# A change to a kernel

A Trainium2 kernel in raw Bass. Each change is traced through the code before it is run; then its result is given, and at the end why.

## The inputs

The reference program's inputs, by name, type and shape:

~~~text
x: float32 [4, 256, 256]
ctx_1024: float32 [4, 256, 128]
g_xattn: float32 [1]
g_ffn: float32 [1]
L0_xattn_in_proj_w: float32 [256, 128]
L0_xattn_conv_w: float32 [256, 4]
L0_xattn_conv_b: float32 [256]
L0_xattn_x_proj_w: float32 [40, 256]
L0_xattn_dt_proj_w: float32 [256, 8]
L0_xattn_dt_proj_b: float32 [256]
L0_xattn_A_log: float32 [256, 16]
L0_xattn_D: float32 [256]
L0_ffn_gate_w: float32 [256, 8]
L0_ffn_gate_b: float32 [8]
L0_ffn_expert_w: float32 [8, 256, 256]
L0_ffn_expert_b: float32 [8, 256]
~~~

## The kernel

This version passes the check below. Parts that the changes do not touch are left out, as marked.

~~~python
from contextlib import ExitStack
import concourse.bass as bass
from concourse import mybir
F32 = mybir.dt.float32
BF16 = mybir.dt.bfloat16
U32 = mybir.dt.uint32
ALU = mybir.AluOpType
ACT = mybir.ActivationFunctionType
P = 128
NB = 4
L = 256
DC = 4
DI = 256
DM = 128
NS = 16
DR = 8
NE = 8
H = DI // P
STRIP = 32
NJ = P // STRIP
GC = P // NS
NK = STRIP // GC
SB = H * NK
STEPS = NB * SB
NT = L // P
XD = DR + 2 * P
BANK = 512
JB = BANK // L
NU = NJ // JB
PARTS = 3
EPS = 1e-5
RESET = 1.0e30
A_LEAST = 1e-27
PAIR = 2
UNITS = NT * NE
WORK = 2
PE_AHEAD = 2
ACT_AHEAD = 2
DA_RING = 4
DU_RING = 3
RING = 7
DIRECT = 2
SUM_LAG = 2
COLS = {}
_at = 0
for _name, _n in (("conv_w", H * DC), ("conv_b", H), ("dt_b", H), ("a_log", H * NK * NJ), ("d", H), ("g", 2),
                  ("gate_b", NE), ("gate_w", 2 * NE), ("iota", NE), ("power", NB * H)):
    COLS[_name] = slice(_at, _at + _n)
    _at += _n
NCOLS = _at
FIRST = (("dt_lo", 0), ("b_rep", 0), ("dt0", 0), ("dt1", 0), ("c_rep", 0), ("dt_lo", 1), ("b_rep", 1))
PREPARE = (("dt_lo", -26), ("b_rep", -25), ("c_rep", -24), ("dt0", -22), ("dt1", -22), ("soft", -20), ("delta", -19),
           ("high", -18), ("rest", -17), ("mid", -12), ("low", -9))
PREPARE_1 = (("c_rep", 0), ("dt0", 0), ("dt1", 0), ("soft", 0), ("delta", 3), ("high", 4), ("rest", 5), ("mid", 7),
             ("low", 8))
Z_AT = (("z_exp", 6), ("z", 13))
FINISH = (("gate", 3), ("yt", 4), ("residual", 4), ("normalize", 6), ("xt", 7), ("logits", 9), ("choose", 9))
UNITS_FROM = 10
UNITS_IN = 13
FINISH_LAG = 4
AHEAD = (("yt", 3), ("residual", 1), ("normalize", 2), ("xt", 0), ("logits", 1), ("choose", 1))
def bank_of(b, unit):
    return NU * SB * (b + 1) + UNITS_FROM + unit * UNITS_IN // UNITS
def summed_late(b, tile):
    return bank_of(b, tile * NE + NE - 1) + FINISH_LAG >= NU * STEPS
def extra(b, unit):
    tile, e = divmod(unit, NE)
    late = summed_late(b, tile)
    return {NE // 2 - 1: [("fold_late" if late else "fold", b, tile)],
            NE - 1: [("combine" if late else "sum", b, tile)]}.get(e, [])
def schedule():
    banks = NU * SB
    last = NB * banks
    at = [[] for _ in range(last + 1)]
    for b in range(NB):
        for name, bank in Z_AT:
            at[banks * b + bank].append((name, b))
    for b in range(1, NB):
        for name, bank in PREPARE_1 if b == 1 else PREPARE:
            at[(0 if b == 1 else banks * b) + bank].append((name, b))
    left = []
    for b in range(NB - 1):
        for name, bank in FINISH:
            at[banks * (b + 1) + bank].append((name, b))
        for unit in range(UNITS):
            here = [("expert", b, unit)] + extra(b, unit)
            bank = bank_of(b, unit)
            if bank < last:
                at[bank] += here
            else:
                left += here
        for tile in range(NT):
            if not summed_late(b, tile):
                at[bank_of(b, tile * NE + NE - 1) + FINISH_LAG].append(("finish", b, tile))
    b = NB - 1
    tail = at[last]
    tail.append(("gate", b))
    for name, ahead in AHEAD:
        tail += left[:ahead] + [(name, b)]
        left = left[ahead:]
    tail += left
    for unit in range(UNITS):
        tail += [("expert", b, unit)] + extra(b, unit)
    return at
SCHEDULE = schedule()
def flamingo_block(nc, ctxt, inpt, xpt, dtwt, vecs, ident_in, pick_in, gather_in, direct_in, x_in, ew_in, eb_in, out):
    es = ExitStack()
    with es:
        def sb(name, shape, dt=F32):
            return es.enter_context(nc.sbuf_tensor(name, shape, dt))
        def pb(name, shape):
            return es.enter_context(nc.psum_tensor(name, shape, F32))
        def sem(name):
            return es.enter_context(nc.semaphore(name))
        turn = nc.dram_tensor("turn", (NB, PARTS, 2, H, P, L), BF16).ap()
        ctx = sb("ctx", [P, NB * L])
        w_in = sb("w_in", [P, DI])
        w_xp = sb("w_xp", [P, H, XD])
        w_dt = sb("w_dt", [DR, DI])
        vec = sb("vec", [P, NCOLS])
        ident = sb("ident", [P, P])
        spread = sb("spread", [PARTS * STRIP, NK, P], BF16)
        gather = sb("gather", [P, NK, STRIP])
        direct = sb("direct", [P, DIRECT, NJ, P])
        xs = sb("xs", [P, NB, H, L])
# ... lines 126 to 133 left out
        stats = sb("stats", [P, NB * H, 6])
# ... lines 135 to 140 left out
        eb_rest = sb("eb_rest", [P, NE * DI // P])
        eb_rows = sb("eb_rows", [P, NE * DI], BF16)
        ones = sb("ones", [P, P], BF16)
        conv = sb("conv", [P, H, NB * L])
        u = sb("u", [P, NB, H, L])
        dt_lo = sb("dt_lo", [DR, 2, L])
        b_rep = sb("b_rep", [P, 3, L])
        c_rep = sb("c_rep", [P, 3, L])
# ... lines 149 to 157 left out
        stack = sb("stack", [PARTS * STRIP, 2, 2, H * NJ, L], BF16)
        da = sb("da", [P, DA_RING, BANK])
        state = sb("state", [P, RING, NJ * L])
        yz = ctx[:, 0:H * L].rearrange("p (h l) -> p h l", h=H)
        skip = sb("skip", [P, H, P])
        x1 = sb("x1", [P, NB, NT, DI])
        stats2 = sb("stats2", [P, NB, NT, 6])
# ... lines 165 to 171 left out
        logits = sb("logits", [P, NT, NE])
# ... lines 173 to 179 left out
        delta_ps = pb("delta_ps", [P, 2, BANK])
        du_ps = pb("du_ps", [P, DU_RING, BANK])
        y_ps = pb("y_ps", [P, H, L])
        work = pb("work", [P, WORK, BANK])
        ld_ctx = [sem(f"ld_ctx{q}") for q in range(NB // PAIR)]
        ld_w, ld_xp, ld_vec, ld_sel, ld_x = sem("ld_w"), sem("ld_xp"), sem("ld_vec"), sem("ld_sel"), sem("ld_x")
        ld_direct = sem("ld_direct")
        ld_eb, ld_ew, eb_moved = sem("ld_eb"), sem("ld_ew"), sem("eb_moved")
        turned_out = [sem(f"turned_out{part}") for part in range(PARTS)]
        turned_in = [sem(f"turned_in{n}") for n in range(H + NB - 1)]
        stored = sem("stored")
        ones_made, eb_split, eb_cleared = sem("ones_made"), sem("eb_split"), sem("eb_cleared")
        z_vars, z_rstd, z_bias = sem("z_vars"), sem("z_rstd"), sem("z_bias")
        z_normed, z_exped, z_lned = sem("z_normed"), sem("z_exped"), sem("z_lned")
        z_sigmoid, z_gated = sem("z_sigmoid"), sem("z_gated")
        tanh_done, a_exped, a_made = sem("tanh_done"), sem("a_exped"), sem("a_made")
        in_ready, tap_done, conv_done = sem("in_ready"), sem("tap_done"), sem("conv_done")
        u_done = sem("u_done")
        sp_abs_done, sp_exped, sp_lned = sem("sp_abs_done"), sem("sp_exped"), sem("sp_lned")
        vals_done, high_done, rest_done, mid_done, low_done = (
            sem("vals_done"), sem("high_done"), sem("rest_done"), sem("mid_done"), sem("low_done"))
        work_ready = sem("work_ready")
# ... lines 202 to 204 left out
        scanned, scaled, summed = sem("scanned"), sem("scaled"), sem("summed")
# ... lines 206 to 208 left out
        masks_done, res_done = sem("masks_done"), sem("res_done")
        sum_step, experts_summed = sem("sum_step"), sem("experts_summed")
        dve_step, skip_made = sem("dve_step"), sem("skip_made")
        def in_bank(q, h):
            return (delta_ps[:, 0, :], delta_ps[:, 1, :], du_ps[:, 0, :], du_ps[:, 1, :])[q * H + h]
        def v(name, i=None):
            s = vec[:, COLS[name]]
            return s if i is None else s[:, i:i + 1]
# ... lines 217 to 219 left out
        def enlist(*item):
            order[item] = len(order)
        for task in all_tasks:
            kind, b = task[0], task[1]
            if kind in ("dt_lo", "b_rep", "c_rep", "dt0", "dt1"):
                enlist(kind, b)
            elif kind == "yt":
                for t in range(NT):
                    enlist("yt", b, t)
            elif kind == "xt":
# ... lines 230 to 235 left out
        def open_slot(pe, *item):
            k = order[item]
            if k >= WORK:
                pe.wait_ge(work_free[k % WORK], k // WORK)
            return work[:, k % WORK, 0:L]
        def await_slot(eng, *item):
            eng.wait_ge(work_ready, order[item] + 1)
            return work[:, order[item] % WORK, 0:L]
        def await_read(eng, *item):
            k = order[item]
            eng.wait_ge(work_free[k % WORK], k // WORK + 1)
        def free_of(*item):
            return work_free[order[item] % WORK]
        def halves_of(b):
            return [slice(h, h + 1) for h in range(H)] if b == 0 else [slice(0, H)]
        def parcels(b, n=None):
            return (0 if b == 0 else H + b - 1) + (len(halves_of(b)) if n is None else n + 1)
        def relu_of(b, t, first, end):
            return relus[:, (b * NT + t) % 2, first * DI:end * DI]
        block = es.enter_context(nc.Block())
        @block.sync
        def _(sp):
            sp.dma_start(w_in[:], inpt).then_inc(ld_w, 16)
            for q in range(NB // PAIR):
                cols = slice(q * PAIR * L, (q + 1) * PAIR * L)
                sp.dma_start(ctx[:, cols], ctxt[:, cols]).then_inc(ld_ctx[q], 16)
            sp.dma_start(w_xp[:], xpt).then_inc(ld_xp, 16)
            sp.dma_start(w_dt[:], dtwt).then_inc(ld_xp, 16)
            sp.dma_start(spread[:], pick_in).then_inc(ld_sel, 16)
            sp.dma_start(gather[:], gather_in).then_inc(ld_sel, 16)
            sp.dma_start(direct[:], direct_in).then_inc(ld_direct, 16)
            sp.dma_start(ident[:], ident_in).then_inc(ld_sel, 16)
            def turn_parts(b):
                if b >= 2:
                    sp.wait_ge(delta_ready, NU * SB * (b - 1))
                    sp.wait_ge(du_ready, NU * SB * (b - 1))
                for n, hs in enumerate(halves_of(b)):
                    for part, done in enumerate((high_done, mid_done, low_done)):
                        sp.wait_ge(done, parcels(b, n))
                        sp.dma_start(turn[b, part, :, hs].rearrange("v h p l -> p v h l"),
                                     parts[:, b % 2, part, :, hs]).then_inc(turned_out[part], 16)
                        if part:
                            gather_part(b, n, hs, part - 1)
                    gather_part(b, n, hs, PARTS - 1)
            def gather_part(b, n, hs, part):
                sp.wait_ge(turned_out[part], 16 * parcels(b, n))
                for which in range(2):
                    source = turn[b, part, which, hs].rearrange("h (j c) l -> c (h j) l", c=STRIP)
                    groups = slice(hs.start * NJ, hs.stop * NJ)
                    sp.dma_start(stack[part * STRIP:(part + 1) * STRIP, b % 2, which, groups],
                                 source).then_inc(turned_in[parcels(b, n) - 1], 16)
            def store(b, t):
                sp.wait_ge(res_done, b * NT + t + 1)
                sp.dma_start(out[b, t * P:(t + 1) * P, :], x1[:, b, t, :]).then_inc(stored, 16)
            turn_parts(0)
            sp.dma_start(ew[:], ew_in).then_inc(ld_ew, 16)
            sp.wait_ge(eb_split, 5)
            sp.wait_ge(eb_cleared, 1)
            for part in range(PARTS):
                sp.dma_start(eb_rows[part:part + 1, :], ebp[:, part, :]).then_inc(eb_moved, 16)
            for tasks in SCHEDULE:
                for task in tasks:
                    if task[0] == "low":
                        turn_parts(task[1])
                    if task[0] in ("combine", "finish"):
                        store(task[1], task[2])
            for arrived in turned_in:
                sp.wait_ge(arrived, 16 * PARTS * 2)
            sp.wait_ge(stored, 16 * NB * NT)
        @block.gpsimd
        def _(pool):
# ... lines 307 to 331 left out
            def low(b, n=0):
                hs = halves_of(b)[n]
                pool.wait_ge(mid_done, parcels(b, n))
                if b >= 2:
                    pool.wait_ge(turned_out[2], 16 * parcels(b - 2))
                nc.gpsimd.tensor_tensor(parts[:, b % 2, 2, :, hs], vals_rest[:, :, hs], parts[:, b % 2, 1, :, hs],
                                        ALU.subtract).then_inc(low_done, 1)
# ... lines 339 to 361 left out
            def fold(b, t):
                for e in (NE // 2 - 2, NE // 2 - 1):
                    await_read(pool, "expert", b, t * NE + e)
                nc.gpsimd.tensor_tensor(relu_of(b, t, 0, 2), relu_of(b, t, 0, 2), relu_of(b, t, 2, 4),
                                        ALU.add).then_inc(sum_step, 1)
# ... lines 367 to 383 left out
            def scale_states(i):
                b = i // SB
                pool.wait_ge(scanned, NU * (i + 1))
                c_wide = c_rep[:, b % 3, :].rearrange("p (a l) -> p a l", a=1).broadcast_to([P, NJ, L])
                strips = state[:, i % RING, :].rearrange("p (j l) -> p j l", j=NJ)
                nc.gpsimd.tensor_tensor(strips, strips, c_wide,
                                        ALU.mult).then_inc(scaled, 1)
# ... lines 391 to 402 left out
        @block.scalar
        def _(act):
            act.dma_start(vec[:], vecs).then_inc(ld_vec, 16)
            act.dma_start(xs[:], x_in.rearrange("b (h p) l -> p (b h) l", p=P)).then_inc(ld_x, 16)
            act.dma_start(eb[:], eb_in).then_inc(ld_eb, 16)
            nc.scalar.preload_act_table_set("silu_and_others")
            act.wait_ge(ld_vec, 16)
            nc.scalar.activation(tanh_g[:], v("g"), ACT.Tanh).then_inc(tanh_done, 1)
            for q in range(NB // PAIR):
                for h in range(H):
                    act.wait_ge(in_ready, H * q + h + 1)
                    nc.scalar.activation(conv[:, h, q * PAIR * L:(q + 1) * PAIR * L], in_bank(q, h), ACT.Identity,
                                         bias=v("conv_b", h), scale=v("conv_w", h * DC + DC - 1)).then_inc(tap_done, 1)
            def exp_delta(m):
                act.wait_ge(delta_ready, m + 1)
                if m >= DA_RING:
                    act.wait_ge(scanned, m - DA_RING + 1)
                for j in range(JB):
                    at = m % (NU * SB) * JB + j
                    cols = slice(j * L, (j + 1) * L)
                    ins = nc.scalar.activation(da[:, m % DA_RING, cols], delta_ps[:, m % 2, cols], ACT.Exp,
                                               scale=a_neg[:, at:at + 1])
                ins.then_inc(da_ready, 1)
            def activate_u(b):
                act.wait_ge(conv_done, H * (b // PAIR + 1))
                nc.scalar.activation(u[:, b], conv[:, :, b * L:(b + 1) * L], ACT.Silu).then_inc(u_done, 1)
            def exp_z(b):
                act.wait_ge(z_bias, 1)
                if b:
                    act.wait_ge(z_gated, b)
                if b >= 2:
                    act.wait_ge(yz_done, b - 1)
                for h in range(H):
                    t = b * H + h
                    ins = nc.scalar.activation(z_norm[:, h, :], xs[:, b, h, :], ACT.Identity, scale=rstd[:, t:t + 1],
                                               bias=neg_mean_rstd[:, t:t + 1])
                ins.then_inc(z_normed, 1)
                act.wait_ge(z_normed, b + 1)
                nc.scalar.activation(gate_z[:, b % 2], z_norm[:], ACT.Exp, scale=-1.0).then_inc(z_exped, 1)
                act.wait_ge(z_exped, b + 1)
                nc.scalar.activation(gate_z[:, b % 2], gate_z[:, b % 2], ACT.Ln, bias=1.0).then_inc(z_lned, 1)
                act.wait_ge(z_lned, b + 1)
                nc.scalar.activation(gate_z[:, b % 2], gate_z[:, b % 2], ACT.Exp, scale=-1.0).then_inc(z_sigmoid, 1)
            def copy_dt_lo(b):
                ps = await_slot(act, "dt_lo", b)
                nc.scalar.activation(dt_lo[:, b % 2, :], ps[0:DR, :], ACT.Copy).then_inc(free_of("dt_lo", b), 1)
            def copy_rep(name, rep, b):
                if b >= 3:
                    act.wait_ge(dbu_done, NU * SB * (b - 2))
                    act.wait_ge(scaled, SB * (b - 2))
                ps = await_slot(act, name, b)
                nc.scalar.activation(rep[:, b % 3, :], ps, ACT.Copy).then_inc(free_of(name, b), 1)
            def soften(h, b):
                ps = await_slot(act, f"dt{h}", b)
                if b:
                    act.wait_ge(vals_done, parcels(b - 1))
                nc.scalar.activation(sp_abs[:, h, :], ps, ACT.Abs, bias=v("dt_b", h)).then_inc(sp_abs_done, 1)
                nc.scalar.activation(sp_relu[:, h, :], ps, ACT.Relu, bias=v("dt_b", h)).then_inc(
                    free_of(f"dt{h}", b), 1)
            def soft(b):
                for n, hs in enumerate(halves_of(b)):
                    soften_exp(b, n, hs)
            def soften_exp(b, n, hs):
                act.wait_ge(sp_abs_done, H * b + hs.stop)
                nc.scalar.activation(sp_exp[:, hs], sp_abs[:, hs], ACT.Exp, scale=-1.0).then_inc(sp_exped, 1)
                act.wait_ge(sp_exped, parcels(b, n))
                nc.scalar.activation(sp_ln[:, hs], sp_exp[:, hs], ACT.Ln, bias=1.0).then_inc(sp_lned, 1)
            def high(b, n=0):
                hs = halves_of(b)[n]
                act.wait_ge(vals_done, parcels(b, n))
                if b >= 2:
                    act.wait_ge(turned_out[0], 16 * parcels(b - 2))
                nc.scalar.activation(parts[:, b % 2, 0, :, hs], vals[:, :, hs], ACT.Copy).then_inc(high_done, 1)
            def mid(b, n=0):
                hs = halves_of(b)[n]
                act.wait_ge(rest_done, parcels(b, n))
                if b >= 2:
                    act.wait_ge(turned_out[1], 16 * parcels(b - 2))
                nc.scalar.activation(parts[:, b % 2, 1, :, hs], vals_rest[:, :, hs], ACT.Copy).then_inc(mid_done, 1)
            def normalize(b):
                act.wait_ge(x1_bias, b + 1)
                for t in range(NT):
                    if b:
                        await_read(act, "xt", b - 1, t)
                    nc.scalar.activation(xn[:, t, :], x1[:, b, t, :], ACT.Identity, scale=rstd2[:, b, t:t + 1],
                                         bias=bias2[:, b, t:t + 1]).then_inc(xn_done, 1)
            def copy_xnt(b):
                for t in range(NT):
                    ps = await_slot(act, "xt", b, t)
                    nc.scalar.activation(xnt[:, b, t], ps.rearrange("p (k c) -> p k c", k=2), ACT.Copy).then_inc(
                        free_of("xt", b, t), 1)
# ... lines 494 to 499 left out
                ps = await_slot(act, "expert", b, unit)
                nc.scalar.activation(relus[:, tile % 2, e * DI:(e + 1) * DI], ps, ACT.Relu,
                                     scale=mask[:, b, unit // NE, e:e + 1]).then_inc(free_of("expert", b, unit), 1)
            run = {"z_exp": exp_z, "dt_lo": copy_dt_lo,
                   "b_rep": lambda b: copy_rep("b_rep", b_rep, b), "c_rep": lambda b: copy_rep("c_rep", c_rep, b),
                   "dt0": lambda b: soften(0, b), "dt1": lambda b: soften(1, b), "soft": soft, "high": high,
                   "mid": mid, "normalize": normalize, "xt": copy_xnt, "expert": expert}
            activate_u(0)
            activate_u(1)
            run["dt_lo"](0)
            run["b_rep"](0)
            act.wait_ge(ld_sel, 48)
            for h in range(H):
                nc.scalar.activation(skip[:, h, :], ident[:], ACT.Copy, scale=v("d", h)).then_inc(skip_made, 1)
            activate_u(2)
            activate_u(3)
            nc.scalar.preload_act_table_set("natural_log_exp_and_others")
            nc.scalar.activation(a_exp[:], v("a_log"), ACT.Exp).then_inc(a_exped, 1)
            for n, hs in enumerate(halves_of(0)):
                run[f"dt{n}"](0)
                soften_exp(0, n, hs)
            for name in ("c_rep",):
                run[name](0)
            act.wait_ge(a_made, 1)
            high(0, 0)
            run["dt_lo"](1)
            mid(0, 0)
            high(0, 1)
            exp_delta(0)
            run["b_rep"](1)
            mid(0, 1)
            for m in range(1, ACT_AHEAD):
                exp_delta(m)
            for i in range(STEPS):
                for n in range(NU):
                    if NU * i + n + ACT_AHEAD < NU * STEPS:
# ... lines 536 to 543 left out
        def _(dve):
            steps = [0]
            def link(ins):
                steps[0] += 1
                ins.then_inc(dve_step, 1)
                dve.wait_ge(dve_step, steps[0])
            def convolve(q):
                cols = slice(q * PAIR * L, (q + 1) * PAIR * L)
                step_of = [0] * H
                for lag in range(1, DC):
                    for h in range(H):
                        ps = in_bank(q, h).rearrange("p (b l) -> p b l", b=PAIR)
                        acc = conv[:, h, cols].rearrange("p (b l) -> p b l", b=PAIR)
                        if lag == 1:
                            dve.wait_ge(tap_done, H * q + h + 1)
                        else:
                            dve.wait_ge(dve_step, step_of[h])
                        ins = nc.vector.scalar_tensor_tensor(
                            out=acc[:, :, lag:], in0=ps[:, :, :L - lag], scalar=v("conv_w", h * DC + DC - 1 - lag),
                            in1=acc[:, :, lag:], op0=ALU.mult, op1=ALU.add)
                        if lag < DC - 1:
                            steps[0] += 1
                            step_of[h] = steps[0]
                            ins.then_inc(dve_step, 1)
                        else:
                            ins.then_inc(conv_done, 1)
            def gate_of_z(b):
                dve.wait_ge(z_sigmoid, b + 1)
                nc.vector.tensor_tensor(gate_z[:, b % 2], z_norm[:], gate_z[:, b % 2], ALU.mult).then_inc(z_gated, 1)
            def delta(b):
                for n, hs in enumerate(halves_of(b)):
                    dve.wait_ge(sp_exped, parcels(b, n))
                    link(nc.vector.tensor_scalar(sp_rest[:, hs], sp_exp[:, hs], 1.0, -1.0, ALU.add, ALU.add))
                    link(nc.vector.tensor_tensor(sp_fix[:, hs], sp_exp[:, hs], sp_rest[:, hs], ALU.subtract))
                    dve.wait_ge(sp_lned, parcels(b, n))
                    link(nc.vector.tensor_tensor(sp_rest[:, hs], sp_ln[:, hs], sp_fix[:, hs], ALU.add))
                    if b:
                        dve.wait_ge(rest_done, parcels(b - 1))
                    if b == 1:
                        dve.wait_ge(delta_ready, NU * DIRECT)
                    link(nc.vector.tensor_tensor(vals[:, 0, hs], sp_relu[:, hs], sp_rest[:, hs], ALU.add))
                    dve.wait_ge(u_done, b + 1)
                    link(nc.vector.tensor_tensor(vals[:, 1, hs], vals[:, 0, hs], u[:, b, hs], ALU.mult))
                    nc.vector.memset(vals[:, 0, hs, 0:1], RESET).then_inc(vals_done, 1)
            def make_dbu(m):
                b = m // (NU * SB)
                dve.wait_ge(du_ready, m + 1)
                if m % (NU * SB) == 0:
                    await_read(dve, "b_rep", b)
                b_wide = b_rep[:, b % 3, :].rearrange("p (a l) -> p a l", a=1).broadcast_to([P, JB, L])
                bank = du_ps[:, m % DU_RING, :].rearrange("p (j l) -> p j l", j=JB)
                nc.vector.tensor_tensor(bank, bank, b_wide, ALU.mult).then_inc(dbu_done, 1)
# ... lines 596 to 604 left out
            def gate(b):
                dve.wait_ge(summed, (b + 1) * SB)
                dve.wait_ge(z_gated, b + 1)
                nc.vector.tensor_tensor(yz[:], y_ps[:], gate_z[:, b % 2], ALU.mult).then_inc(yz_done, 1)
# ... lines 609 to 633 left out
            def fold_late(b, t):
                for e in (NE // 2 - 2, NE // 2 - 1):
                    await_read(dve, "expert", b, t * NE + e)
                link(nc.vector.tensor_tensor(relu_of(b, t, 0, 2), relu_of(b, t, 0, 2), relu_of(b, t, 2, 4), ALU.add))
            def finish(b, t):
                dve.wait_ge(experts_summed, b * NT + t + 1)
                nc.vector.scalar_tensor_tensor(out=x1[:, b, t, :], in0=relu_of(b, t, 0, 1),
                                               scalar=half_tanh[:, 0:1], in1=x1[:, b, t, :], op0=ALU.mult,
                                               op1=ALU.add).then_inc(res_done, 1)
            def combine(b, t):
                def relu(first, end):
                    return relu_of(b, t, first, end)
                def onto_x1(e):
                    return nc.vector.scalar_tensor_tensor(out=x1[:, b, t, :], in0=relu(e, e + 1),
                                                          scalar=half_tanh[:, 0:1], in1=x1[:, b, t, :],
                                                          op0=ALU.mult, op1=ALU.add)
# ... lines 650 to 655 left out
                link(onto_x1(0))
                await_read(dve, "expert", b, t * NE + NE - 1)
                onto_x1(NE - 1).then_inc(res_done, 1)
            run = {"z": gate_of_z, "delta": delta, "gate": gate, "residual": residual,
                   "choose": choose, "fold_late": fold_late, "finish": finish, "combine": combine}
            convolve(0)
            convolve(1)
            dve.wait_ge(ld_x, 16)
            for t in range(NB * H):
                last = nc.vector.bn_stats(stats[:, t, :], xs[:, t // H, t % H, :])
            link(last)
            for t in range(NB * H):
                last = nc.vector.bn_aggr(moments[:, t, :], stats[:, t, :])
            link(last)
# ... lines 670 to 672 left out
            nc.vector.tensor_scalar(a_neg[:], a_exp[:], A_LEAST, -1.0, ALU.max, ALU.mult).then_inc(a_made, 1)
            dve.wait_ge(tanh_done, 1)
            link(nc.vector.tensor_scalar(half_tanh[:], tanh_g[:, 1:2], 0.5, None, ALU.mult))
            delta(0)
            make_dbu(0)
            for i in range(STEPS):
                for n in range(NU):
                    if NU * i + n + 1 < NU * STEPS:
                        make_dbu(NU * i + n + 1)
# ... lines 682 to 694 left out
                    run[task[0]](*task[1:])
        @block.tensor
        def _(pe):
            pe.wait_ge(ld_w, 16)
            for q in range(NB // PAIR):
                pe.wait_ge(ld_ctx[q], 16)
                for h in range(H):
                    nc.tensor.matmul(in_bank(q, h), w_in[:, h * P:(h + 1) * P],
                                     ctx[:, q * PAIR * L:(q + 1) * PAIR * L], start=True,
                                     stop=True).then_inc(in_ready, 1)
            def project_u(name, cols, b):
                pe.wait_ge(u_done, b + 1)
                ps = open_slot(pe, name, b)
                for h in range(H):
                    ins = nc.tensor.matmul(ps[0:cols.stop - cols.start, :], w_xp[:, h, cols], u[:, b, h, :],
                                           start=(h == 0), stop=(h == H - 1))
                ins.then_inc(work_ready, 1)
            def project_dt(h, b):
                await_read(pe, "dt_lo", b)
                ps = open_slot(pe, f"dt{h}", b)
                nc.tensor.matmul(ps, w_dt[:, h * P:(h + 1) * P], dt_lo[:, b % 2, :], start=True,
                                 stop=True).then_inc(work_ready, 1)
# ... lines 717 to 728 left out
            def spread_unit(m):
                b = m // (NU * SB)
                if m == 0:
                    pe.wait_ge(ld_direct, 16)
                    pe.wait_ge(conv_done, H * NB // PAIR)
                    pe.wait_ge(vals_done, 1)
                if m == NU * DIRECT:
                    pe.wait_ge(ld_sel, 48)
# ... lines 737 to 796 left out
            run = {"dt_lo": lambda b: project_u("dt_lo", slice(0, DR), b),
                   "b_rep": lambda b: project_u("b_rep", slice(DR, DR + P), b),
                   "c_rep": lambda b: project_u("c_rep", slice(DR + P, DR + 2 * P), b),
                   "dt0": lambda b: project_dt(0, b), "dt1": lambda b: project_dt(1, b),
                   "yt": turn_y, "xt": turn_xn, "logits": choose, "expert": expert}
            pe.wait_ge(ld_xp, 32)
            for name, b in FIRST:
                run[name](b)
# ... lines 805 to 820 left out
def kernel(x, ctx_1024, g_xattn, g_ffn, L0_xattn_in_proj_w, L0_xattn_conv_w, L0_xattn_conv_b, L0_xattn_x_proj_w,
# ... lines 822 to 827 left out
    def halves(a):
        a = np.asarray(a).reshape(H, P, -1)
        return a.transpose(1, 0, 2).reshape(P, -1)
    def rows(a):
        return np.broadcast_to(np.asarray(a).reshape(1, -1), (P, np.asarray(a).size))
    a_log = np.asarray(L0_xattn_A_log).reshape(H, NJ, NK, GC, NS).transpose(3, 4, 0, 2, 1).reshape(P, H * NK * NJ)
    vecs = np.concatenate([
        halves(L0_xattn_conv_w), halves(L0_xattn_conv_b), halves(L0_xattn_dt_proj_b), a_log, halves(L0_xattn_D),
        rows(g_xattn), rows(g_ffn), rows(L0_ffn_gate_b), halves(L0_ffn_gate_w),
        rows(np.arange(NE, dtype=np.float32)), rows(np.full(NB * H, -0.5, np.float32))], axis=1)
    choice = np.zeros((STRIP, NK, GC, NS), np.float32)
# ... lines 839 to 843 left out
    xp = np.concatenate([xp[:DR], np.tile(xp[DR:DR + NS], (GC, 1)), np.tile(xp[DR + NS:], (GC, 1))], axis=0)
    arrays = {
        "ctxt": np.asarray(ctx_1024).transpose(2, 0, 1).reshape(DM, NB * L),
        "inpt": np.asarray(L0_xattn_in_proj_w).T,
        "xpt": xp.T.reshape(H, P, XD).transpose(1, 0, 2),
        "dtwt": np.asarray(L0_xattn_dt_proj_w).T,
        "vecs": vecs,
        "ident_in": np.eye(P, dtype=np.float32),
        "pick_in": np.tile(choice, (PARTS, 1, 1)).astype(ml_dtypes.bfloat16),
# ... lines 853 to 861 left out
    aps = {k: nc.dram_tensor(k, a.shape, mybir.dt.from_np(a.dtype), kind="ExternalInput").ap()
           for k, a in arrays.items()}
    out = nc.dram_tensor("out", (NB, L, DI), F32, kind="ExternalOutput").ap()
# ... lines 865 to 867 left out
~~~

## The check

Each version is built for the chip and then run in the instruction-level simulator with its race detector on. The run must end, and the outputs must be finite and agree with the reference within bounds. A version can fail by a data race, a semaphore race, a deadlock, NaN or inf, wrong values, a read of memory that it has not written, or a refusal by the build. The simulator fills memory that was never written with NaN and refuses most reads of bytes that still belong to an earlier tile.

## Change 1, to the kernel above

~~~diff
--- before.py
+++ after.py
@@ -39,20 +39,22 @@
 DA_RING = 4
 DU_RING = 3
 RING = 7
-DIRECT = 2
+DIRECT = 3
 SUM_LAG = 2
+WARM = 34
 COLS = {}
 _at = 0
-for _name, _n in (("conv_w", H * DC), ("conv_b", H), ("dt_b", H), ("a_log", H * NK * NJ), ("d", H), ("g", 2),
+for _name, _n in (("conv_b", H), ("dt_b", H), ("a_log", H * NK * NJ), ("d", H), ("g", 2),
                   ("gate_b", NE), ("gate_w", 2 * NE), ("iota", NE), ("power", NB * H)):
     COLS[_name] = slice(_at, _at + _n)
     _at += _n
 NCOLS = _at
-FIRST = (("dt_lo", 0), ("b_rep", 0), ("dt0", 0), ("dt1", 0), ("c_rep", 0), ("dt_lo", 1), ("b_rep", 1))
-PREPARE = (("dt_lo", -26), ("b_rep", -25), ("c_rep", -24), ("dt0", -22), ("dt1", -22), ("soft", -20), ("delta", -19),
-           ("high", -18), ("rest", -17), ("mid", -12), ("low", -9))
-PREPARE_1 = (("c_rep", 0), ("dt0", 0), ("dt1", 0), ("soft", 0), ("delta", 3), ("high", 4), ("rest", 5), ("mid", 7),
-             ("low", 8))
+FIRST = (("dt_lo", 0), ("dt0", 0), ("dt1", 0), ("b_rep", 0))
+PREPARE = (("dt_lo", -20), ("b_rep", -19), ("c_rep", -18), ("dt0", -18), ("dt1", -18), ("soft", -16), ("delta", -15),
+           ("high", -14), ("rest", -13), ("mid", -10), ("low", -8))
+PREPARE_1 = (("dt_lo", 3), ("b_rep", 3), ("c_rep", 4), ("dt0", 4), ("dt1", 4), ("soft", 5), ("delta", 6), ("high", 7),
+             ("rest", 7), ("mid", 9), ("low", 9))
+INPUT = {1: ((0, 0), 1, 2), 2: ((6, 7), 8, 9), 3: ((10, 11), 12, 13)}
 Z_AT = (("z_exp", 6), ("z", 13))
 FINISH = (("gate", 3), ("yt", 4), ("residual", 4), ("normalize", 6), ("xt", 7), ("logits", 9), ("choose", 9))
 UNITS_FROM = 10
@@ -75,6 +77,12 @@
     for b in range(NB):
         for name, bank in Z_AT:
             at[banks * b + bank].append((name, b))
+    at[0].append(("c_rep", 0))
+    for b, (halves, sigmoid, activate) in INPUT.items():
+        for h, bank in enumerate(halves):
+            at[bank].append(("in", b, h))
+        at[sigmoid].append(("sigmoid", b))
+        at[activate].append(("u", b))
     for b in range(1, NB):
         for name, bank in PREPARE_1 if b == 1 else PREPARE:
             at[(0 if b == 1 else banks * b) + bank].append((name, b))
@@ -103,7 +111,7 @@
         tail += [("expert", b, unit)] + extra(b, unit)
     return at
 SCHEDULE = schedule()
-def flamingo_block(nc, ctxt, inpt, xpt, dtwt, vecs, ident_in, pick_in, gather_in, direct_in, x_in, ew_in, eb_in, out):
+def flamingo_block(nc, ctxt, inpt, xpt, dtwt, vecs, ident_in, pick_in, gather_in, direct_in, x_in, ew_in, eb_in, taps_in, out):
     es = ExitStack()
     with es:
         def sb(name, shape, dt=F32):
@@ -115,6 +123,8 @@
         turn = nc.dram_tensor("turn", (NB, PARTS, 2, H, P, L), BF16).ap()
         ctx = sb("ctx", [P, NB * L])
         w_in = sb("w_in", [P, DI])
+        taps = sb("taps", [P, DC, DI])
+        w_tap = sb("w_tap", [P, DC, DI])
         w_xp = sb("w_xp", [P, H, XD])
         w_dt = sb("w_dt", [DR, DI])
         vec = sb("vec", [P, NCOLS])
@@ -141,7 +151,8 @@
         eb_rest = sb("eb_rest", [P, NE * DI // P])
         eb_rows = sb("eb_rows", [P, NE * DI], BF16)
         ones = sb("ones", [P, P], BF16)
-        conv = sb("conv", [P, H, NB * L])
+        minus_cb = sb("minus_cb", [P, H])
+        sig = sb("sig", [P, H, L])
         u = sb("u", [P, NB, H, L])
         dt_lo = sb("dt_lo", [DR, 2, L])
         b_rep = sb("b_rep", [P, 3, L])
@@ -158,7 +169,7 @@
         stack = sb("stack", [PARTS * STRIP, 2, 2, H * NJ, L], BF16)
         da = sb("da", [P, DA_RING, BANK])
         state = sb("state", [P, RING, NJ * L])
-        yz = ctx[:, 0:H * L].rearrange("p (h l) -> p h l", h=H)
+        yz = sb("yz", [P, H, L])
         skip = sb("skip", [P, H, P])
         x1 = sb("x1", [P, NB, NT, DI])
         stats2 = sb("stats2", [P, NB, NT, 6])
@@ -181,8 +192,9 @@
         du_ps = pb("du_ps", [P, DU_RING, BANK])
         y_ps = pb("y_ps", [P, H, L])
         work = pb("work", [P, WORK, BANK])
-        ld_ctx = [sem(f"ld_ctx{q}") for q in range(NB // PAIR)]
-        ld_w, ld_xp, ld_vec, ld_sel, ld_x = sem("ld_w"), sem("ld_xp"), sem("ld_vec"), sem("ld_sel"), sem("ld_x")
+        ld_ctx = [sem(f"ld_ctx{q}") for q in range(2)]
+        ld_taps = [sem(f"ld_taps{tap}") for tap in range(DC)]
+        ld_w, ld_xp, ld_vec, ld_sel, ld_x = sem("ld_w"), sem("ld_xp"), sem("ld_vec"), sem("ld_sel"), [sem(f"ld_x{q}") for q in range(2)]
         ld_direct = sem("ld_direct")
         ld_eb, ld_ew, eb_moved = sem("ld_eb"), sem("ld_ew"), sem("eb_moved")
         turned_out = [sem(f"turned_out{part}") for part in range(PARTS)]
@@ -193,8 +205,8 @@
         z_normed, z_exped, z_lned = sem("z_normed"), sem("z_exped"), sem("z_lned")
         z_sigmoid, z_gated = sem("z_sigmoid"), sem("z_gated")
         tanh_done, a_exped, a_made = sem("tanh_done"), sem("a_exped"), sem("a_made")
-        in_ready, tap_done, conv_done = sem("in_ready"), sem("tap_done"), sem("conv_done")
-        u_done = sem("u_done")
+        tap_scaled, in_ready, u_first = sem("tap_scaled"), sem("in_ready"), sem("u_first")
+        cb_made, sig_exped, sig_lned, sig_done = sem("cb_made"), sem("sig_exped"), sem("sig_lned"), sem("sig_done")
         sp_abs_done, sp_exped, sp_lned = sem("sp_abs_done"), sem("sp_exped"), sem("sp_lned")
         vals_done, high_done, rest_done, mid_done, low_done = (
             sem("vals_done"), sem("high_done"), sem("rest_done"), sem("mid_done"), sem("low_done"))
@@ -209,8 +221,6 @@
         masks_done, res_done = sem("masks_done"), sem("res_done")
         sum_step, experts_summed = sem("sum_step"), sem("experts_summed")
         dve_step, skip_made = sem("dve_step"), sem("skip_made")
-        def in_bank(q, h):
-            return (delta_ps[:, 0, :], delta_ps[:, 1, :], du_ps[:, 0, :], du_ps[:, 1, :])[q * H + h]
         def v(name, i=None):
             s = vec[:, COLS[name]]
             return s if i is None else s[:, i:i + 1]
@@ -223,6 +233,8 @@
             kind, b = task[0], task[1]
             if kind in ("dt_lo", "b_rep", "c_rep", "dt0", "dt1"):
                 enlist(kind, b)
+            elif kind == "in":
+                enlist(*task)
             elif kind == "yt":
                 for t in range(NT):
                     enlist("yt", b, t)
@@ -246,6 +258,12 @@
             eng.wait_ge(work_free[k % WORK], k // WORK + 1)
         def free_of(*item):
             return work_free[order[item] % WORK]
+        def await_u(eng, b):
+            if b:
+                for h in range(H):
+                    await_read(eng, "in", b, h)
+            else:
+                eng.wait_ge(u_first, H)
         def halves_of(b):
             return [slice(h, h + 1) for h in range(H)] if b == 0 else [slice(0, H)]
         def parcels(b, n=None):
@@ -256,14 +274,16 @@
         @block.sync
         def _(sp):
             sp.dma_start(w_in[:], inpt).then_inc(ld_w, 16)
-            for q in range(NB // PAIR):
-                cols = slice(q * PAIR * L, (q + 1) * PAIR * L)
-                sp.dma_start(ctx[:, cols], ctxt[:, cols]).then_inc(ld_ctx[q], 16)
+            for tap in reversed(range(DC)):
+                sp.dma_start(taps[:, tap, :], taps_in[tap:tap + 1, :].broadcast_to([P, DI])).then_inc(ld_taps[tap], 16)
+                if tap == DC - 1:
+                    sp.dma_start(ctx[:, 0:L], ctxt[:, 0:L]).then_inc(ld_ctx[0], 16)
             sp.dma_start(w_xp[:], xpt).then_inc(ld_xp, 16)
             sp.dma_start(w_dt[:], dtwt).then_inc(ld_xp, 16)
+            sp.dma_start(direct[:], direct_in).then_inc(ld_direct, 16)
+            sp.dma_start(ctx[:, L:], ctxt[:, L:]).then_inc(ld_ctx[1], 16)
             sp.dma_start(spread[:], pick_in).then_inc(ld_sel, 16)
             sp.dma_start(gather[:], gather_in).then_inc(ld_sel, 16)
-            sp.dma_start(direct[:], direct_in).then_inc(ld_direct, 16)
             sp.dma_start(ident[:], ident_in).then_inc(ld_sel, 16)
             def turn_parts(b):
                 if b >= 2:
@@ -384,6 +404,8 @@
             def scale_states(i):
                 b = i // SB
                 pool.wait_ge(scanned, NU * (i + 1))
+                if i % SB == 0:
+                    await_read(pool, "c_rep", b)
                 c_wide = c_rep[:, b % 3, :].rearrange("p (a l) -> p a l", a=1).broadcast_to([P, NJ, L])
                 strips = state[:, i % RING, :].rearrange("p (j l) -> p j l", j=NJ)
                 nc.gpsimd.tensor_tensor(strips, strips, c_wide,
@@ -403,16 +425,13 @@
         @block.scalar
         def _(act):
             act.dma_start(vec[:], vecs).then_inc(ld_vec, 16)
-            act.dma_start(xs[:], x_in.rearrange("b (h p) l -> p (b h) l", p=P)).then_inc(ld_x, 16)
+            for q in range(2):
+                pair = slice(q * PAIR, (q + 1) * PAIR)
+                act.dma_start(xs[:, pair], x_in[pair].rearrange("b (h p) l -> p (b h) l", p=P)).then_inc(ld_x[q], 16)
             act.dma_start(eb[:], eb_in).then_inc(ld_eb, 16)
             nc.scalar.preload_act_table_set("silu_and_others")
             act.wait_ge(ld_vec, 16)
             nc.scalar.activation(tanh_g[:], v("g"), ACT.Tanh).then_inc(tanh_done, 1)
-            for q in range(NB // PAIR):
-                for h in range(H):
-                    act.wait_ge(in_ready, H * q + h + 1)
-                    nc.scalar.activation(conv[:, h, q * PAIR * L:(q + 1) * PAIR * L], in_bank(q, h), ACT.Identity,
-                                         bias=v("conv_b", h), scale=v("conv_w", h * DC + DC - 1)).then_inc(tap_done, 1)
             def exp_delta(m):
                 act.wait_ge(delta_ready, m + 1)
                 if m >= DA_RING:
@@ -423,9 +442,24 @@
                     ins = nc.scalar.activation(da[:, m % DA_RING, cols], delta_ps[:, m % 2, cols], ACT.Exp,
                                                scale=a_neg[:, at:at + 1])
                 ins.then_inc(da_ready, 1)
-            def activate_u(b):
-                act.wait_ge(conv_done, H * (b // PAIR + 1))
-                nc.scalar.activation(u[:, b], conv[:, :, b * L:(b + 1) * L], ACT.Silu).then_inc(u_done, 1)
+            def first_u():
+                for h in range(H):
+                    act.wait_ge(in_ready, h + 1)
+                    nc.scalar.activation(u[:, 0, h, :], du_ps[:, h, 0:L], ACT.Silu, bias=v("conv_b", h)).then_inc(
+                        u_first, 1)
+            def exp_in(b, h):
+                ps = await_slot(act, "in", b, h)
+                if h == 0 and b == 1:
+                    act.wait_ge(cb_made, 1)
+                if h == 0 and b > 1:
+                    await_u(act, b - 1)
+                nc.scalar.activation(sig[:, h, :], ps, ACT.Exp, bias=minus_cb[:, h:h + 1], scale=-1.0).then_inc(
+                    sig_exped, 1)
+            def sigmoid(b):
+                act.wait_ge(sig_exped, H * b)
+                nc.scalar.activation(sig[:], sig[:], ACT.Ln, bias=1.0).then_inc(sig_lned, 1)
+                act.wait_ge(sig_lned, b)
+                nc.scalar.activation(sig[:], sig[:], ACT.Exp, scale=-1.0).then_inc(sig_done, 1)
             def exp_z(b):
                 act.wait_ge(z_bias, 1)
                 if b:
@@ -500,36 +534,27 @@
                 ps = await_slot(act, "expert", b, unit)
                 nc.scalar.activation(relus[:, tile % 2, e * DI:(e + 1) * DI], ps, ACT.Relu,
                                      scale=mask[:, b, unit // NE, e:e + 1]).then_inc(free_of("expert", b, unit), 1)
-            run = {"z_exp": exp_z, "dt_lo": copy_dt_lo,
+            run = {"z_exp": exp_z, "in": exp_in, "sigmoid": sigmoid, "dt_lo": copy_dt_lo,
                    "b_rep": lambda b: copy_rep("b_rep", b_rep, b), "c_rep": lambda b: copy_rep("c_rep", c_rep, b),
                    "dt0": lambda b: soften(0, b), "dt1": lambda b: soften(1, b), "soft": soft, "high": high,
                    "mid": mid, "normalize": normalize, "xt": copy_xnt, "expert": expert}
-            activate_u(0)
-            activate_u(1)
-            run["dt_lo"](0)
-            run["b_rep"](0)
-            act.wait_ge(ld_sel, 48)
-            for h in range(H):
-                nc.scalar.activation(skip[:, h, :], ident[:], ACT.Copy, scale=v("d", h)).then_inc(skip_made, 1)
-            activate_u(2)
-            activate_u(3)
+            first_u()
             nc.scalar.preload_act_table_set("natural_log_exp_and_others")
             nc.scalar.activation(a_exp[:], v("a_log"), ACT.Exp).then_inc(a_exped, 1)
             for n, hs in enumerate(halves_of(0)):
                 run[f"dt{n}"](0)
                 soften_exp(0, n, hs)
-            for name in ("c_rep",):
-                run[name](0)
+            run["b_rep"](0)
             act.wait_ge(a_made, 1)
+            exp_delta(0)
             high(0, 0)
-            run["dt_lo"](1)
+            exp_delta(1)
             mid(0, 0)
             high(0, 1)
-            exp_delta(0)
-            run["b_rep"](1)
             mid(0, 1)
-            for m in range(1, ACT_AHEAD):
-                exp_delta(m)
+            act.wait_ge(ld_sel, 48)
+            for h in range(H):
+                nc.scalar.activation(skip[:, h, :], ident[:], ACT.Copy, scale=v("d", h)).then_inc(skip_made, 1)
             for i in range(STEPS):
                 for n in range(NU):
                     if NU * i + n + ACT_AHEAD < NU * STEPS:
@@ -547,31 +572,17 @@
                 steps[0] += 1
                 ins.then_inc(dve_step, 1)
                 dve.wait_ge(dve_step, steps[0])
-            def convolve(q):
-                cols = slice(q * PAIR * L, (q + 1) * PAIR * L)
-                step_of = [0] * H
-                for lag in range(1, DC):
-                    for h in range(H):
-                        ps = in_bank(q, h).rearrange("p (b l) -> p b l", b=PAIR)
-                        acc = conv[:, h, cols].rearrange("p (b l) -> p b l", b=PAIR)
-                        if lag == 1:
-                            dve.wait_ge(tap_done, H * q + h + 1)
-                        else:
-                            dve.wait_ge(dve_step, step_of[h])
-                        ins = nc.vector.scalar_tensor_tensor(
-                            out=acc[:, :, lag:], in0=ps[:, :, :L - lag], scalar=v("conv_w", h * DC + DC - 1 - lag),
-                            in1=acc[:, :, lag:], op0=ALU.mult, op1=ALU.add)
-                        if lag < DC - 1:
-                            steps[0] += 1
-                            step_of[h] = steps[0]
-                            ins.then_inc(dve_step, 1)
-                        else:
-                            ins.then_inc(conv_done, 1)
+            def activate_u(b):
+                dve.wait_ge(sig_done, b)
+                for h in range(H):
+                    ps = await_slot(dve, "in", b, h)
+                    nc.vector.scalar_tensor_tensor(out=u[:, b, h, :], in0=ps, scalar=v("conv_b", h), in1=sig[:, h, :],
+                                                   op0=ALU.add, op1=ALU.mult).then_inc(free_of("in", b, h), 1)
             def gate_of_z(b):
                 dve.wait_ge(z_sigmoid, b + 1)
                 nc.vector.tensor_tensor(gate_z[:, b % 2], z_norm[:], gate_z[:, b % 2], ALU.mult).then_inc(z_gated, 1)
-            def delta(b):
-                for n, hs in enumerate(halves_of(b)):
+            def delta(b, parts_of_b=None):
+                for n, hs in enumerate(halves_of(b)) if parts_of_b is None else parts_of_b:
                     dve.wait_ge(sp_exped, parcels(b, n))
                     link(nc.vector.tensor_scalar(sp_rest[:, hs], sp_exp[:, hs], 1.0, -1.0, ALU.add, ALU.add))
                     link(nc.vector.tensor_tensor(sp_fix[:, hs], sp_exp[:, hs], sp_rest[:, hs], ALU.subtract))
@@ -582,7 +593,7 @@
                     if b == 1:
                         dve.wait_ge(delta_ready, NU * DIRECT)
                     link(nc.vector.tensor_tensor(vals[:, 0, hs], sp_relu[:, hs], sp_rest[:, hs], ALU.add))
-                    dve.wait_ge(u_done, b + 1)
+                    await_u(dve, b)
                     link(nc.vector.tensor_tensor(vals[:, 1, hs], vals[:, 0, hs], u[:, b, hs], ALU.mult))
                     nc.vector.memset(vals[:, 0, hs, 0:1], RESET).then_inc(vals_done, 1)
             def make_dbu(m):
@@ -656,14 +667,23 @@
                 link(onto_x1(0))
                 await_read(dve, "expert", b, t * NE + NE - 1)
                 onto_x1(NE - 1).then_inc(res_done, 1)
-            run = {"z": gate_of_z, "delta": delta, "gate": gate, "residual": residual,
+            run = {"z": gate_of_z, "u": activate_u, "delta": delta, "gate": gate, "residual": residual,
                    "choose": choose, "fold_late": fold_late, "finish": finish, "combine": combine}
-            convolve(0)
-            convolve(1)
-            dve.wait_ge(ld_x, 16)
-            for t in range(NB * H):
-                last = nc.vector.bn_stats(stats[:, t, :], xs[:, t // H, t % H, :])
-            link(last)
+            dve.wait_ge(ld_w, 16)
+            for tap in reversed(range(DC)):
+                dve.wait_ge(ld_taps[tap], 16)
+                nc.vector.tensor_tensor(w_tap[:, tap, :], w_in[:], taps[:, tap, :], ALU.mult).then_inc(tap_scaled, 1)
+            dve.wait_ge(ld_vec, 16)
+            nc.vector.tensor_scalar(minus_cb[:], v("conv_b"), -1.0, None, ALU.mult).then_inc(cb_made, 1)
+            def stats_of_x(q):
+                dve.wait_ge(ld_x[q], 16)
+                for t in range(q * PAIR * H, (q + 1) * PAIR * H):
+                    ins = nc.vector.bn_stats(stats[:, t, :], xs[:, t // H, t % H, :])
+                return ins
+            stats_of_x(0)
+            ps = await_slot(dve, "dt_lo", 0)
+            nc.vector.tensor_copy(dt_lo[:, 0, :], ps[0:DR, :]).then_inc(free_of("dt_lo", 0), 1)
+            link(stats_of_x(1))
             for t in range(NB * H):
                 last = nc.vector.bn_aggr(moments[:, t, :], stats[:, t, :])
             link(last)
@@ -673,8 +693,10 @@
             nc.vector.tensor_scalar(a_neg[:], a_exp[:], A_LEAST, -1.0, ALU.max, ALU.mult).then_inc(a_made, 1)
             dve.wait_ge(tanh_done, 1)
             link(nc.vector.tensor_scalar(half_tanh[:], tanh_g[:, 1:2], 0.5, None, ALU.mult))
-            delta(0)
+            first = list(enumerate(halves_of(0)))
+            delta(0, first[:1])
             make_dbu(0)
+            delta(0, first[1:])
             for i in range(STEPS):
                 for n in range(NU):
                     if NU * i + n + 1 < NU * STEPS:
@@ -695,15 +717,26 @@
                     run[task[0]](*task[1:])
         @block.tensor
         def _(pe):
-            pe.wait_ge(ld_w, 16)
-            for q in range(NB // PAIR):
-                pe.wait_ge(ld_ctx[q], 16)
-                for h in range(H):
-                    nc.tensor.matmul(in_bank(q, h), w_in[:, h * P:(h + 1) * P],
-                                     ctx[:, q * PAIR * L:(q + 1) * PAIR * L], start=True,
-                                     stop=True).then_inc(in_ready, 1)
+            pe.wait_ge(ones_made, 1)
+            for n in range(WARM):
+                nc.tensor.matmul(delta_ps[:, 0, 0:P], ones[:], ones[:], start=True, stop=True)
+            def convolve(ps, b, h):
+                for lag in range(DC):
+                    if b == 0 and h == 0:
+                        pe.wait_ge(tap_scaled, lag + 1)
+                    ins = nc.tensor.matmul(ps[:, lag:L], w_tap[:, DC - 1 - lag, h * P:(h + 1) * P],
+                                           ctx[:, b * L:(b + 1) * L - lag], start=(lag == 0), stop=(lag == DC - 1))
+                return ins
+            pe.wait_ge(ld_ctx[0], 16)
+            for h in range(H):
+                convolve(du_ps[:, h, 0:L], 0, h).then_inc(in_ready, 1)
+            def project_in(b, h):
+                if b == 1 and h == 0:
+                    pe.wait_ge(ld_ctx[1], 16)
+                ps = open_slot(pe, "in", b, h)
+                convolve(ps, b, h).then_inc(work_ready, 1)
             def project_u(name, cols, b):
-                pe.wait_ge(u_done, b + 1)
+                await_u(pe, b)
                 ps = open_slot(pe, name, b)
                 for h in range(H):
                     ins = nc.tensor.matmul(ps[0:cols.stop - cols.start, :], w_xp[:, h, cols], u[:, b, h, :],
@@ -730,7 +763,7 @@
                 b = m // (NU * SB)
                 if m == 0:
                     pe.wait_ge(ld_direct, 16)
-                    pe.wait_ge(conv_done, H * NB // PAIR)
+                    pe.wait_ge(u_first, H)
                     pe.wait_ge(vals_done, 1)
                 if m == NU * DIRECT:
                     pe.wait_ge(ld_sel, 48)
@@ -798,7 +831,7 @@
                    "b_rep": lambda b: project_u("b_rep", slice(DR, DR + P), b),
                    "c_rep": lambda b: project_u("c_rep", slice(DR + P, DR + 2 * P), b),
                    "dt0": lambda b: project_dt(0, b), "dt1": lambda b: project_dt(1, b),
-                   "yt": turn_y, "xt": turn_xn, "logits": choose, "expert": expert}
+                   "in": project_in, "yt": turn_y, "xt": turn_xn, "logits": choose, "expert": expert}
             pe.wait_ge(ld_xp, 32)
             for name, b in FIRST:
                 run[name](b)
@@ -832,7 +865,7 @@
         return np.broadcast_to(np.asarray(a).reshape(1, -1), (P, np.asarray(a).size))
     a_log = np.asarray(L0_xattn_A_log).reshape(H, NJ, NK, GC, NS).transpose(3, 4, 0, 2, 1).reshape(P, H * NK * NJ)
     vecs = np.concatenate([
-        halves(L0_xattn_conv_w), halves(L0_xattn_conv_b), halves(L0_xattn_dt_proj_b), a_log, halves(L0_xattn_D),
+        halves(L0_xattn_conv_b), halves(L0_xattn_dt_proj_b), a_log, halves(L0_xattn_D),
         rows(g_xattn), rows(g_ffn), rows(L0_ffn_gate_b), halves(L0_ffn_gate_w),
         rows(np.arange(NE, dtype=np.float32)), rows(np.full(NB * H, -0.5, np.float32))], axis=1)
     choice = np.zeros((STRIP, NK, GC, NS), np.float32)
@@ -845,6 +878,7 @@
     arrays = {
         "ctxt": np.asarray(ctx_1024).transpose(2, 0, 1).reshape(DM, NB * L),
         "inpt": np.asarray(L0_xattn_in_proj_w).T,
+        "taps_in": np.asarray(L0_xattn_conv_w).reshape(DI, DC).T,
         "xpt": xp.T.reshape(H, P, XD).transpose(1, 0, 2),
         "dtwt": np.asarray(L0_xattn_dt_proj_w).T,
         "vecs": vecs,
~~~

### Trace

1. The diff in order.
 - Constants: `DIRECT` 2→3, `WARM = 34`. `conv_w` leaves `COLS`. `FIRST`, `PREPARE` and `PREPARE_1` are re-timed, and `INPUT` is new.
 - `schedule()`: adds `c_rep` 0 at bank 0 and the tasks `in`, `sigmoid`, `u`.
 - Buffers: adds `taps`, `w_tap`, `minus_cb`, `sig` and a separate `yz`; `conv` is gone.
 - Semaphores: `ld_taps`, `ld_x` and `ld_ctx` lists, `tap_scaled`, `u_first`, `cb_made`, `sig_*`. `tap_done`, `conv_done` and `u_done` are gone.
 - SP and ACT loads: taps broadcast, ctx and xs split.
 - Pool: `await_read` on `c_rep` each batch.
 - ACT: `first_u`, `exp_in`, `sigmoid`, new startup order.
 - DVE: tap scaling, `minus_cb`, `activate_u`, dt_lo 0 copy, `delta(0)` split.
 - PE: warm matmuls, convolution by four matmuls, `project_in`.
 - Host: `taps_in`, vecs without `conv_w`.

2. Arithmetic. `taps_in` is (DC, DI), and `w_tap[:, tap]` = w_in × tap row. Lag 0 uses tap 3 over all 256 columns with `start=True`. Lags 1 to 3 write `ps[:, lag:L]` from `ctx[:, b*L:(b+1)*L-lag]`, so each column t gets x[t-lag] and the first columns get zero padding. The Trainium skill's PSUM page says `first_mm` clears the bank's bits and later matmuls add where the bit is set. Lag 0 set all 256 columns, so the adds are right. For b≥1, `sig` = exp(-ln(1+exp(-x-cb))) and u = (x+cb)·sig, which is Silu. `in0` is PSUM and `in1` is SBUF, so there is only one PSUM tensor input.

3. First loads. DVE waits `ld_w` and `ld_taps[tap]`, scales taps 3,2,1,0, and increments `tap_scaled`. PE at b=0,h=0 waits `lag + 1` before reading `w_tap[:, 3-lag]`. h=1 follows the value 4. ctx columns 0:256 are behind `ld_ctx[0]`, the rest behind `ld_ctx[1]` at in(1,0). `minus_cb` is behind `ld_vec`, and ACT waits `cb_made`. Closed.

4. PSUM at startup. The 34 warm matmuls write `delta_ps` bank 0, all by PE in order, both operands bf16 and `ones_made` awaited. The lines that make `ones` are left out. The first input goes to du banks 0 and 1; `first_u` reads them; `spread_unit(0)` waits `u_first` 2 before overwriting. Closed.

5. Work ring. k: dt_lo0=0, dt0=1, dt1=2, b_rep0=3, c_rep0=4, in(1,0)=5, in(1,1)=6, dt_lo1=7, b_rep1=8, c_rep1=9, dt0=10, dt1=11, in(2,0)=12, in(2,1)=13, in(3,0)=14, in(3,1)=15, dt_lo2=16. Could ACT and DVE increments of `work_free` satisfy the wrong wait? Each slot is reopened only after its previous free, so the increments to one semaphore are ordered. ACT's exp reads end before `sig_done`, and DVE's free comes after that. Closed.

6. Startup cycle? PE dt_lo0 needs u_first 2. DVE reaches its dt_lo0 copy after taps, `minus_cb` and `stats_of_x(0)`, which need only loads. ACT then softens dt0 and dt1, with k2 opened after k0 is freed and k3 after k1, and copies b_rep0. DVE delta half 0 gives `vals_done` 1; PE spreads 0; `make_dbu(0)` has b_rep0 read. ACT `exp_delta(0)` needs that spread only. `high(0,0)` needs `vals_done` 1, `exp_delta(1)` the second spread, and `high(0,1)` the second delta. skip waits `ld_sel` 48, issued by SP before `turn_parts(0)`. No cycle.

7. Banks 0 to 4. in(1,0), in(1,1) hold both slots until `u` 1 at DVE bank 2. PE next opens k7 at bank 3, needing `work_free[1]` 3. DVE bank 2 needs du_ready 4 (PE issued spread 3 by bank 1) and ACT's bank 1 sigmoid. Closed.

8. Tight place: PE bank 12 opens dt_lo2 (k16, slot 0), needing in(3,0) freed, but `u` 3 is at DVE bank 13. DVE bank 13 does `make_dbu(14)`, needing du_ready 15, which is spread 14. That is issued at PE bank 12; is it before or after the tasks? The PE loop is left out. The passing version settles it: its dt1 of batch 1 at bank 0 (k9) needed c_rep 1 (k7) read, which ACT did after `exp_delta(2)`, needing spread 2. PE's bank 0 spread therefore came before its tasks. So spread 14 is out. ACT bank 12 runs `exp_delta(14)`, then `sigmoid` 3, which stands before dt_lo2 because INPUT is appended before PREPARE. `z` 0 at bank 13 needs ACT bank 6. Scan 13 needs da from ACT bank 11. State step 6 uses a fresh ring slot of 7. No cycle.

9. `sig` reuse: `exp_in(b,0)` for b>1 waits both frees of in(b-1), that is, DVE's reads. For b=3, ACT bank 10 waits `u` 2 at DVE bank 9, whose inputs come from earlier banks. `sigmoid` counts 2, 4, 6 match `H * b`.

10. `DIRECT` 3: m 0..5 read half 0 of vals, ready at `vals_done` 1. `delta(1)` waits `delta_ready` 6 before overwriting. Does the du matmul of m=5 still read `vals[:,1]`? DVE at bank 6 has passed `make_dbu(7)`, du_ready 8. Closed. The host's making of `direct_in` is left out.

11. The `ld_sel` wait moves from m=4 to m=6, issued at PE bank 4. Sums with lag 2 begin at step 2, the same bank. Could `gather` be read first? `sum_states` is left out. It multiplies by `skip`, and `skip_made` follows ACT's `ld_sel` 48. The printed lines show no unordered read.

12. `c_rep` 0 now lands at bank 0; Pool reads it after `await_read`, `work_free[0]` 3. `b_rep` is awaited in `make_dbu`. In `copy_rep(3)`, dbu_done 16 and scaled 8 are met long before banks 29 and 30. dt_lo by DVE (b=0) and ACT (b=2) share half 0; ACT's `work_ready` wait follows the dt1 0 matmul on PE.

13. Later batches. b=2: delta 17, high 18, rest 19, mid 22, low 24, needed by spread 32 at bank 30. b=3: slots at 28 to 30 between experts. dt1 3 needs c_rep 3 read at ACT bank 30 after `exp_delta(32)`, whose spread is first on PE. SP's store of finish(0,0) at bank 35 precedes low 3 at 40, and DVE bank 35 does not need it. Closed.

14. Space: +4096 +4096 +2048 (direct) +2048 (sig) +2048 (yz) −8192 (conv) and small pieces, about +6 KiB. With likely shapes for the hidden buffers the total is near 196 KiB against about 208 usable. `yz` no longer aliases ctx, which stays live until in(3,1). PSUM stays at 2+3+1+2 = 8 banks.

15. `link(stats_of_x(1))` waits on the last of DVE's statistics. The Trainium skill gives VectorE a strict FIFO, so the earlier ones precede it. xs by ACT and others is reached through `z_bias`.

16. Weighing: no fault follows from the printed lines. The riskiest new access is dt_lo2 at bank 12 taking in(3,0)'s slot, closed by spread 14 being issued before the tasks and by `sigmoid` 3 standing ahead of dt_lo2. The residual risk is in left-out lines. The forecast is a pass.

Verdict before the run: it passes the check (chance of passing: 82 in 100).

### Result

The version passed the check. It also gave the right result on a Trainium2 chip.

## Why change 1 passed

A near version failed with a data race:

~~~text
RaceCondition: Single-core race (core 0)
READ(c_rep) without proper synchronization with prior op WRITE(c_rep) which is Activation instruction #30, but this READ is only synchronized with Activation instructions through #25.
Prior Instruction I-454 : ACT Activation wait:S[work_ready]>=5 out=[dt.float32@c_rep_set:[[768, 128], [1, 256]]] in=[dt.float32@work_set:[[1024, 128], [1, 256]], 0, 1, 0] func=ActivationFunctionType.Copy  update:S[work_free0]++1
[cut]
~~~

From that version to this one (the hunks that bear on the fault; 5 others are left out):

~~~diff
--- before.py
+++ after.py
@@ -404,4 +405,6 @@
                 b = i // SB
                 pool.wait_ge(scanned, NU * (i + 1))
+                if i % SB == 0:
+                    await_read(pool, "c_rep", b)
                 c_wide = c_rep[:, b % 3, :].rearrange("p (a l) -> p a l", a=1).broadcast_to([P, NJ, L])
                 strips = state[:, i % RING, :].rearrange("p (j l) -> p j l", j=NJ)
~~~

The change moves `("c_rep", 0)` from `FIRST` and ACT's startup to `at[0]`. In the kernel before it, ACT ran `run[name](0)` for `c_rep` ahead of `exp_delta(0)`. Pool's `pool.wait_ge(scanned, NU * (i + 1))` therefore reached the copy through `da_ready` and the scans. Now ACT issues `exp_delta(0)` and `exp_delta(1)` at startup and copies `c_rep` 0 in the loop. Pool's first `scale_states` waits for `scanned` 2, whose da banks can both be finished before that copy.

The new line `await_read(pool, "c_rep", b)` closes this. `c_rep` 0 is item 4 of `order`, so Pool waits for `work_free[0]` to reach 4 // 2 + 1 = 3, the increment of the copy itself. In batch 1 item 9 gives `work_free[1]` 5.

The near version lacked that line. Its message names the write with `wait:S[work_ready]>=5` and `S[work_free0]++1`, which is item 4, Activation #30, while the read was ordered only through #25. The reader's instruction is cut off; it is likely the first `scale_states`, the only printed reader of `c_rep`. The deciding rule comes from the message: a read must be ordered after the write of its bytes. The code gives the counts.

The trace in hindsight. The forecast was right. Step 12 decided it: "Pool reads it after `await_read`, `work_free[0]` 3" names the line and the right value. It did not say why the `scanned` wait had stopped being enough, and step 16 ranked the `dt_lo2` slot as riskier. Steps 4, 10 and 11 rested partly on left-out lines. Step 8 inferred the PE loop order, and step 14's total near 196 KiB was a guess. The pass settles that the build has the space and that the slot ring does not hang in the simulator; the chip run also finished with the right result.

To carry over. When a producer's copy is moved later on its engine's queue, recheck every reader whose only wait reached that copy through a later instruction of the same queue, and look for a wait on the copy's own increment.
